# A change to a kernel

A Trainium2 kernel in raw Bass. Each change is traced through the code before it is run; then its result is given, and at the end why.

## The inputs

The reference program's inputs, by name, type and shape:

~~~text
x: float32 [3125, 128]
src: int32 [50000]
dst: int32 [50000]
edge_weight1: float32 [50000, 1]
L1_gnn_W: float32 [128, 128]
L1_gnn_att_src: float32 [4, 32]
L1_gnn_att_dst: float32 [4, 32]
L1_gnn_bias: float32 [128]
L1_gnn_gamma: float32 [128]
L1_gnn_beta: float32 [128]
L2_gnn_W_in: float32 [128, 128]
L2_gnn_b_in: float32 [128]
L2_gnn_Wq: float32 [2, 128, 128]
L2_gnn_bq: float32 [2, 128]
L2_gnn_Wk: float32 [2, 128, 128]
L2_gnn_bk: float32 [2, 128]
L2_gnn_Wv: float32 [2, 128, 128]
L2_gnn_bv: float32 [2, 128]
L2_gnn_We: float32 [2, 1, 128]
L2_gnn_Wskip: float32 [2, 128, 128]
L2_gnn_bskip: float32 [2, 128]
L2_gnn_Wbeta: float32 [2, 384, 1]
L2_gnn_bn_gamma: float32 [2, 128]
L2_gnn_bn_beta: float32 [2, 128]
L3_gnn_Wn: float32 [128, 128]
L3_gnn_bn: float32 [128]
L3_gnn_WQ: float32 [4, 128, 128]
L3_gnn_bQ: float32 [4, 128]
L3_gnn_WK: float32 [4, 128, 128]
L3_gnn_bK: float32 [4, 128]
L3_gnn_WV: float32 [4, 128, 128]
L3_gnn_bV: float32 [4, 128]
L3_gnn_WO: float32 [4, 128, 128]
L3_gnn_bO: float32 [4, 128]
L3_gnn_ln_g: float32 [4, 128]
L3_gnn_ln_b: float32 [4, 128]
L3_gnn_Wout: float32 [128, 128]
L3_gnn_bout: float32 [128]
~~~

## The kernel

This version passes the check below. Parts that the changes do not touch are left out, as marked.

~~~python
from contextlib import ExitStack
import concourse.bass as bass
from concourse import mybir
ALU = mybir.AluOpType
ACT = mybir.ActivationFunctionType
X = mybir.AxisListType.X
F32 = mybir.dt.float32
I32 = mybir.dt.int32
BF16 = mybir.dt.bfloat16
U8 = mybir.dt.uint8
P = 128
D = 128
HEADS = 4
RANKS = 4
RING = 4
RECORDS = 8
GROUP = 5
L1_LAYERS, L2_LAYERS, L3_LAYERS = 1, 2, 4
STEPS = 16
MASKED = 1e30
UNSET = -1e29
# ... lines 22 to 25 left out
RANK_VECTOR_TILES = 12
LN_VECTOR_TILES = 15
class Count:
    def __init__(self, sem, base=0):
        self.sem, self.base, self.n = sem, base, 0
    def did(self, instruction, by=1):
        instruction.then_inc(self.sem, by)
        self.n += by
        return self.n
    def need(self, engine, mark):
        if isinstance(self.base, int) and self.base + mark == 0:
            return
        engine.wait_ge(self.sem, self.base + mark)
def spread(ap, axis, n):
    shape = list(ap.shape)
    return ap.unsqueeze(axis).to_broadcast(shape[:axis] + [n] + shape[axis:])
def program(nc, a, out):
    N = a["x"].shape[0]
    E = a["src"].shape[0]
    T = -(-N // P)
    NP = T * P
    LAST = N - (T - 1) * P
    GROUPS = T // GROUP
# ... lines 49 to 51 left out
    IC = -(-(E // RANKS + T + E // (RANKS * P) + 3 * RECORDS) // P)
    ITEMS = P * IC
    C = D // HEADS
# ... lines 55 to 57 left out
    with ExitStack() as ctx:
        def sb(name, shape, dt=F32):
            return ctx.enter_context(nc.sbuf_tensor(name, shape, dt))
        def sem(name):
            return ctx.enter_context(nc.semaphore(name))
# ... lines 63 to 70 left out
        tables = [nc.dram_tensor(f"table{n}", [NP, w], F32).ap() for n, w in enumerate(row_width)]
        x_all = sb("x_all", [P, T, D])
        h_all = sb("h_all", [P, T, D])
        stage = sb("stage", [P, T * 512])
        acc = sb("acc", [P, T * HEADS * (C + 2)])
        ta = sb("ta", [P, T, D])
        tb = sb("tb", [P, T, D])
        rows = sb("rows", [P, RING, RANKS, 256])
        prod = sb("prod", [P, RANKS, D])
        pv = sb("pv", [P, RING, RANKS, HEADS * (C + 2)])
        slot = sb("slot", [P, RING, SLOT])
        sources = sb("sources", [P, RING, RANKS])
        ident = sb("ident", [P, P])
# ... lines 84 to 89 stand in the diff
        x_id = sb("x_id", [P, T], I32)
        run_max = sb("run_max", [P, T, HEADS])
        qe = sb("qe", [P, T, HEADS])
        s = sb("s", [P, RANKS + 1, HEADS])
        s_w = sb("s_w", [P, RANKS, HEADS])
        mx = sb("mx", [P, HEADS])
# ... lines 96 to 98 left out
        htile = sb("htile", [P, GROUP, D])
        hT = sb("hT", [P, GROUP, D])
        sm = sb("sm", [P, 12, T])
        eps_ln = sb("eps_ln", [P, 1])
        ln_stats = sb("ln_stats", [P, T, 6])
        ln_mv = sb("ln_mv", [P, T, 2])
        left = sb("left", [P, T])
        n_blk = sb("n_blk", [1, 4, T])
        n_blk_i = sb("n_blk_i", [1, 2, T], I32)
# ... lines 108 to 121 left out
        ps = ctx.enter_context(nc.psum_tensor("ps", [P, 8, 512], F32))
# ... lines 123 to 137 left out
        w_in = sb("w_in", [P, 4 * D])
        b_in = sb("b_in", [P, 4 * D])
        w_out = sb("w_out", [P, D])
        v_out = sb("v_out", [P, 3 * D])
# ... lines 142 to 148 left out
        def into_L3(l):
            return into_layer([a[f"L3_gnn_W{k}"][l] for k in ("K", "V", "Q")],
                              [a[f"L3_gnn_b{k}"][l] for k in ("K", "V", "Q")])
# ... lines 152 to 155 left out
        def out_of_L3(l):
            return [(w_out[:, :], a["L3_gnn_WO"][l])] + [
                (v_out[:, k * D:(k + 1) * D], a[f"L3_gnn_{n}"][l].partition_broadcast(P))
                for k, n in enumerate(("bO", "ln_g", "ln_b"))]
        params_in = Count(sem("params_in"))
        loaded = Count(sem("loaded"))
        x_gathered = Count(sem("x_gathered"))
        out_stored = Count(sem("out_stored"))
        stored = Count(sem("stored"))
        scattered = Count(sem("scattered"))
        vector_did = Count(sem("vector_did"))
        scalar_did = Count(sem("scalar_did"))
        tensor_did = Count(sem("tensor_did"))
        pool_did = Count(sem("pool_did"))
        hots_ready, hots_used = sem("hots_ready"), sem("hots_used")
# ... lines 171 to 176 stand in the diff
        scan_gathered = [[sem(f"scan_gathered{j}_{r}") for r in range(RANKS)] for j in range(2)]
        h_copied = sem("h_copied")
        scan_did, scan_free, scan_slots_free = sem("scan_did"), sem("scan_free"), sem("scan_slots_free")
        record_did = sem("record_did")
        sources_loaded = [sem(f"sources_loaded{j}") for j in range(RING)]
        slot_loaded = [sem(f"slot_loaded{j}") for j in range(RING)]
        rows_gathered_in = [[sem(f"rows_gathered{n}_{j}") for j in range(RING)] for n in range(1 + L2_LAYERS + L3_LAYERS)]
        pool_go, sync_go, vector_go, scalar_go = sem("pool_go"), sem("sync_go"), sem("vector_go"), sem("scalar_go")
        step_did = sem("step_did")
        shifted, exp_did, summed, ring_free = sem("shifted"), sem("exp_did"), sem("summed"), sem("ring_free")
        V, A, G, Q = nc.vector, nc.scalar, nc.gpsimd, nc.sync
        def vec_op(ins):
            vector_did.need(V, vector_did.did(ins))
        def act_op(ins):
            scalar_did.need(A, scalar_did.did(ins))
        def tiles(engine, quad):
            word = engine.value_load(tile_row.bitcast(I32)[0:1, bass.ds(quad, 1)], min_val=0, max_val=0x7FFFFFFF)
            return [engine.snap((word >> (8 * j)) & 31).with_bounds(min_val=0, max_val=T - 1) for j in range(4)]
        flat = lambda t3: t3.rearrange("p t d -> p (t d)")
# ... lines 196 to 241 left out
            def _(pool):
                pool_did.did(G.memset(src_e, 0))
                pool_did.did(G.memset(w_e, 0.0))
                pool_did.did(G.memset(dst_e, NULL_KEY))
                pool_did.did(G.iota(iota_i[:, :], [[1, P]], 0, 0))
                pool_did.did(G.iota(part_i[:, :], [[0, 1]], 0, 1))
                pool_did.did(G.memset(onesf[:, :], 1.0))
# ... lines 249 to 263 left out
        with nc.Block() as block:
# ... lines 265 to 279 left out
            def _(pe):
                nc.tensor.matmul(hist, zero_b, zero_b[:, 0:T], start=True, stop=False,
                                 skip_group_check=True).then_inc(hots_used, 2)
                with pe.Fori(0, EC // CHUNK // 2) as q:
                    for b in range(2):
# ... lines 285 to 288 left out
                        mm.then_inc(hots_used, 1)
# ... lines 290 to 292 left out
            def _(pool):
                for k in range(RANKS):
                    pool_did.did(G.tensor_copy(ebs.bitcast(I32)[:, :, k], src_e[:, k:k + EC]))
                    pool_did.did(G.tensor_copy(ebs[:, :, RANKS + k], w_e[:, k:k + EC]))
            @block.sync
            def _(sp):
                pool_did.need(sp, pool_did.n)
                stored.did(sp.dma_start(edge_rows.rearrange("(p e) k -> p (e k)", p=P),
                                        ebs.rearrange("p e k -> p (e k)")), 16)
                stored.need(sp, stored.n)
# ... lines 303 to 311 left out
            def _(pool):
                pool_did.did(G.iota(n_i[:, :], [[P, T]], 0, 1))
            @block.vector
            def _(dve):
                vec_op(V.tensor_copy(cnt, hist))
                pool_did.need(dve, pool_did.n)
                vec_op(V.tensor_copy(n_rev, n_i[:, :]))
                vec_op(V.tensor_scalar(n_rev, n_rev, -1.0, 4095.0, ALU.mult, ALU.add))
                vec_op(V.tensor_scalar(key, cnt, 4095.0, 4096.0, ALU.min, ALU.mult))
                vec_op(V.tensor_tensor(key, key, n_rev, ALU.add))
            @block.tensor
            def _(pe):
                vector_did.need(pe, vector_did.n)
                nc.tensor.matmul(ps[:, 1, 0:T], below[:, :], cnt, start=True, stop=True)
                nc.tensor.matmul(ps[:, 2, 0:T], onesf[:, :], cnt, start=True, stop=True)
                tensor_did.did(nc.tensor.transpose(ps[0:T, 3, 0:P], key, ident[:, :]))
            @block.scalar
            def _(act):
                tensor_did.need(act, tensor_did.n)
                scalar_did.did(A.copy(keyT[:, :], ps[0:T, 3, 0:P]))
            @block.sync
            def _(sp):
                scalar_did.need(sp, scalar_did.n)
                stored.did(sp.dma_start(key_row, keyT[:, :]), 16)
                stored.need(sp, stored.n)
                loaded.did(sp.dma_start(flat(ta[:, :, :]), key_row.rearrange("t p -> (t p)").partition_broadcast(P)), 16)
                loaded.need(sp, loaded.n)
        keys_ready = vector_did.n + 9
        with nc.Block() as block:
            @block.vector
            def _(dve):
# ... lines 343 to 356 left out
                rest = slice(RANK_VECTOR_TILES, T)
# ... lines 358 to 360 left out
            def _(act):
                vector_did.need(act, keys_ready)
                for t in range(RANK_VECTOR_TILES, T):
                    act_op(A.activation(flat(h_all[:, :, :]), flat(ta[:, :, :]), ACT.Sign, bias=sm[:, 5, t:t + 1],
                                        accum_out=pos[:, t:t + 1]))
            @block.gpsimd
            def _(pool):
                for t in range(T):
                    vector_did.need(pool, min(keys_ready + 2 * t + 2, vector_did.n))
                    scattered.did(G.indirect_dma_start(
                        out=ranked, out_offset=bass.IndirectOffsetOnAxis(ap=pos_i[:, t:t + 1], axis=0),
                        in_=rec[:, t, :], in_offset=None), 16)
            @block.sync
            def _(sp):
                scattered.need(sp, scattered.n)
                loaded.did(sp.dma_start(rec[:, :, :], ranked.rearrange("(t p) c -> p t c", p=P)), 16)
                loaded.need(sp, loaded.n)
        def vector_block(*steps):
            with nc.Block() as block:
                @block.vector
                def _(dve):
                    for step in steps:
                        vec_op(step())
# ... lines 384 to 386 left out
                def _(sp):
                    for dst, src in copies:
                        loaded.did(sp.dma_start(dst, src), 16)
                    loaded.need(sp, loaded.n)
# ... lines 391 to 398 left out
            def _(pe):
                tensor_did.did(nc.tensor.transpose(ps[0:T, 0, 0:P], node_deg[:, :], ident[:, :]))
            @block.vector
            def _(dve):
                tensor_did.need(dve, tensor_did.n)
                vec_op(V.tensor_reduce(maxT[:, :], ps[0:T, 0, 0:P], X, ALU.max))
        with nc.Block() as block:
            @block.tensor
            def _(pe):
                tensor_did.did(nc.tensor.transpose(ps[0:1, 1, 0:T], maxT[:, :], ident[0:T, 0:T]))
            @block.vector
            def _(dve):
                tensor_did.need(dve, tensor_did.n)
                row = lambda k: n_blk[:, k, :]
                vec_op(V.tensor_scalar(row(0), ps[0:1, 1, 0:T], float(RANKS - 1), None, ALU.add))
                vec_op(V.tensor_copy(n_blk_i[:, 0, :], row(0)))
                vec_op(V.tensor_scalar(n_blk_i[:, 1, :], n_blk_i[:, 0, :], 2, None, ALU.arith_shift_right))
                vec_op(V.tensor_copy(row(0), n_blk_i[:, 1, :]))
                vec_op(V.tensor_tensor_scan(row(2), onesf[0:1, 0:T], row(0), 0.0, ALU.mult, ALU.add))
                vec_op(V.tensor_tensor(row(1), row(2), row(0), ALU.subtract))
                vec_op(V.memset(row(3), 0.0))
# ... lines 420 to 432 stand in the diff
            @block.gpsimd
            def _(pool):
                pool_did.did(G.iota(item_i[:, :], [[1, IC]], 0, IC))
        with nc.Block() as block:
            @block.tensor
            def _(pe):
                tensor_did.did(nc.tensor.matmul(ps[:, 2, 0:4 * T], onesf[0:1, :], n_blk[:, :, :].rearrange("p k t -> p (k t)"),
                                                start=True, stop=True))
            @block.vector
            def _(dve):
# ... lines 443 to 445 left out
                blocks, before, upto = per_tile[:, 0, :], per_tile[:, 1, :], per_tile[:, 2, :]
# ... lines 447 to 478 left out
            def _(pool):
                for t in range(T):
                    x_gathered.did(G.indirect_dma_start(
                        out=x_all[:, t, :], out_offset=None, in_=a["x"],
                        in_offset=bass.IndirectOffsetOnAxis(ap=x_id[:, t:t + 1], axis=0)), 16)
                x_gathered.need(pool, x_gathered.n)
# ... lines 485 to 495 left out
        def layer_norm(dst, src, relu=False, gamma=None, beta=None, stats_at=None, factors_only=False):
            stats, mean_var, rstd, shift = ln_stats[:, :, :], ln_mv[:, :, :], sm[:, 0, :], sm[:, 1, :]
            with nc.Block() as block:
                @block.vector
                def _(dve):
                    if stats_at is None:
                        for t in range(T):
                            mark = vector_did.did(V.bn_stats(stats[:, t, :], src[:, t, :]))
                        vector_did.need(dve, mark)
                    else:
                        dve.wait_ge(stats_did, stats_at)
                    for t in range(T):
                        mark = vector_did.did(V.bn_aggr(mean_var[:, t, :], stats[:, t, :]))
# ... lines 509 to 532 left out
                def _(act):
# ... lines 534 to 538 left out
                    for t in range(LN_VECTOR_TILES, T):
                        scalar_did.did(A.activation(dst[:, t, :], src[:, t, :], ACT.Relu if relu else ACT.Identity,
                                                    bias=shift[:, t:t + 1], scale=rstd[:, t:t + 1]))
        layer_norm(None, x_all[:, :, :], factors_only=True)
        TW = row_width[0]
        table_rows = stage[:, 0:T * TW].rearrange("p (t d) -> p t d", d=TW)
        y2_all = sb("y2_all", [P, T])
        index_of = sb("index_of", [P, RECORDS], I32)
        record = sb("record", [P, RECORDS, SLOT])
        with nc.Block() as block:
# ... lines 549 to 560 stand in the diff
                    sp.sem_inc(record_stored[j], 16)
        with nc.Block() as block:
            @block.scalar
            def _(act):
                for t in range(T):
                    scalar_did.did(A.activation(h_all[:, t, :], x_all[:, t, :], ACT.Relu, bias=sm[:, 1, t:t + 1],
# ... lines 567 to 575 left out
            def _(dve):
                vec_op(V.memset(table_rows[:, :, D + 1:TW], 0.0))
                n = dve.value_load(counts[0:1, 1:2], min_val=1, max_val=ITEMS // RECORDS - 2)
                with dve.Fori(0, n) as q:
                    tile_of = tiles(dve, q * 2) + tiles(dve, q * 2 + 1)
                    for j in range(RECORDS):
# ... lines 582 to 586 left out
                        rest = left[:, bass.ds(t, 1)]
# ... lines 588 to 595 left out
            def _(pool):
                n = pool.value_load(counts[0:1, 1:2], min_val=1, max_val=ITEMS // RECORDS - 2)
                with pool.Fori(0, n) as q:
                    for j in range(RECORDS):
                        pool.wait_ge(record_did, q * (5 * RECORDS) + (5 * j + 2))
                        pool.sem_inc(pool_go, 1)
                        G.indirect_dma_start(
                            out=record[:, j, 0:2 * RANKS], out_offset=None, in_=edge_rows,
                            in_offset=bass.IndirectOffsetOnAxis(ap=index_of[:, j:j + 1], axis=0)
                        ).then_inc(record_gathered[j], 16)
            @block.sync
            def _(sp):
# ... lines 608 to 614 left out
                for j in range(RECORDS):
                    sp.wait_ge(record_stored[j], n * 16 + 16)
                    sp.sem_inc(sync_go, 1)
        projections, groups_added = [0], [0]
        ln_flat = ln_stats[:, :, :].rearrange("p t k -> p (t k)")
        def project(src, weight, bias, dst_of, cols, table=None, width=0, afterwards=(), plus=None,
                    dst=None, stats=False):
            added = groups_added[0]
            groups_added[0] += GROUPS if plus is not None else 0
            base = projections[0] * T
            projections[0] += 1
            with nc.Block() as block:
                @block.scalar
                def _(act):
                    with act.Fori(0, T // GROUP) as q:
                        A.copy(htile[:, :, :].rearrange("p k d -> p (k d)"),
                               src[:, bass.ds(q * (GROUP * D), GROUP * D)]).then_inc(staged_tile, 1)
                        act.wait_ge(transposed, q + (base // GROUP + 1))
                        act.wait_ge(projected, q * GROUP + (base + 1))
                        hT_flat = hT[:, :, :].rearrange("p k d -> p (k d)")
                        A.copy(hT_flat[:, 0:4 * D], ps[:, 5, :])
                        A.copy(hT_flat[:, 4 * D:GROUP * D], ps[:, 6, 0:D]).then_inc(turned, 1)
                @block.tensor
                def _(pe):
                    with pe.Fori(0, T // GROUP) as q:
                        pe.wait_ge(staged_tile, q + (base // GROUP + 1))
                        for k in range(GROUP):
                            mm = nc.tensor.transpose(ps[:, 5 + k // 4, (k % 4) * D:(k % 4) * D + D], htile[:, k, :], ident[:, :])
                        mm.then_inc(transposed, 1)
                        pe.wait_ge(turned, q + (base // GROUP + 1))
                        for k in range(GROUP):
                            pe.wait_ge(evacuated, q * GROUP + (base + k + 1))
# ... lines 647 to 649 left out
                def _(dve):
                    with dve.Fori(0, T // GROUP) as q:
                        for k in range(GROUP):
                            dve.wait_ge(projected, q * GROUP + (base + k + 2))
# ... lines 654 to 659 left out
                        if plus is not None:
                            group = bass.ds(q * (GROUP * D), GROUP * D)
                            dve.wait_ge(evacuated, q * GROUP + (base + 2 * GROUP))
                            V.tensor_tensor(plus[:, group], plus[:, group], dst[:, group], ALU.add).then_inc(group_added, 1)
                            if stats:
                                dve.wait_ge(group_added, q + (added + 1))
                                for k in range(GROUP):
                                    V.bn_stats(ln_flat[:, bass.ds(q * (GROUP * 6) + k * 6, 6)],
                                               plus[:, bass.ds(q * (GROUP * D) + k * D, D)]).then_inc(stats_did, 1)
                    for n, step in enumerate(afterwards):
                        if n == 0:
                            dve.wait_ge(evacuated, base + GROUP + T)
# ... lines 672 to 682 left out
                elif table is not None:
                    @block.gpsimd
                    def _(pool):
                        for t in range(T):
                            pool.wait_ge(evacuated, base + GROUP + t + 1)
                            scattered.did(G.indirect_dma_start(
                                out=table, out_offset=bass.IndirectOffsetOnAxis(ap=node_id[:, t:t + 1], axis=0),
                                in_=stage[:, t * width:t * width + table.shape[1]], in_offset=None), 16)
                        scattered.need(pool, scattered.n)
        def scatter(table, width, meanwhile=()):
            with nc.Block() as block:
                @block.vector
                def _(dve):
                    for step in meanwhile:
                        vec_op(step())
                @block.gpsimd
                def _(pool):
                    for t in range(T):
                        scattered.did(G.indirect_dma_start(
                            out=table, out_offset=bass.IndirectOffsetOnAxis(ap=node_id[:, t:t + 1], axis=0),
                            in_=stage[:, t * width:t * width + table.shape[1]], in_offset=None), 16)
                    scattered.need(pool, scattered.n)
# ... lines 705 to 726 left out
        STEP = MESSAGES + RANKS * 26
        scatter(tables[0], TW, (lambda: V.memset(u_all, 0.0), lambda: V.memset(state[:, :], 0.0)))
        with nc.Block() as block:
            @block.sync
            def _(sp):
                n = sp.value_load(counts[0:1, 2:3], min_val=2, max_val=ITEMS // 2 - 1)
                with sp.Fori(0, n) as q:
                    for j in range(2):
                        sp.wait_ge(scan_slots_free, q * 2 + (j + 1))
                        sp.sem_inc(sync_go, 1)
# ... lines 737 to 741 left out
            def _(pool):
                n = pool.value_load(counts[0:1, 2:3], min_val=2, max_val=ITEMS // 2 - 1)
                with pool.Fori(0, n) as q:
                    for j in range(2):
                        pool.wait_ge(scan_slots_in[j], q * (16 * GROUP) + 16 * GROUP)
                        for r in range(RANKS):
                            pool.wait_ge(scan_free, q * (2 * RANKS) + (j * RANKS + r + 1))
                            pool.sem_inc(pool_go, 1)
# ... lines 750 to 765 left out
            def _(dve):
# ... lines 767 to 769 left out
                class Messages:
                    def __init__(self, j, pair, g):
                        self.j, self.pair, self.part = j, pair, 0
                        self.y2 = spread(y2_all[:, bass.ds(g * GROUP, GROUP)], 1, RANKS)
                    def next(self, did):
# ... lines 775 to 828 left out
                        elif part == 13:
                            V.memset(e_t3[:, 0, 0:1], 0.0).then_inc(scan_slots_free, 1)
                        self.mark = did.n
                def totals(j, g, base, ahead):
# ... lines 833 to 843 left out
                    dve.wait_ge(scan_did, base)
                    m_u, m_st, m_t2 = 0, 0, 0
                    for r in range(RANKS):
# ... lines 847 to 901 left out
                        V.memset(r_hu[:, 0:1], 0.0).then_inc(scan_free, 1)
# ... lines 903 to 918 left out
                with dve.Fori(0, n) as q:
                    base = dve.snap(q * (2 * STEP) + (ready + STEP))
# ... lines 921 to 933 left out
            def _(dve):
                vec_op(V.tensor_tensor(ta[:, :, :], total_v, h_all[:, :, :], ALU.mult))
                vec_op(V.tensor_reduce(k5, ta[:, :, :], X, ALU.add))
                vec_op(V.tensor_scalar(k4, node_deg[:, :], 1.0, None, ALU.max))
                vec_op(V.reciprocal(k4, k4))
            @block.scalar
            def _(act):
                for t in range(T):
                    scalar_did.did(A.activation(tb[:, t, :], total_v[:, t, :], ACT.Square, accum_out=k6[:, t:t + 1]))
                scalar_did.need(act, scalar_did.n)
                scalar_did.did(A.activation(nrm, k6, ACT.Sqrt))
# ... lines 945 to 964 left out
            def _(act):
                scalar_did.did(A.activation(k1, k1, ACT.Ln))
# ... lines 967 to 974 left out
            def _(act):
                scalar_did.did(A.activation(k1, k1, ACT.Tanh))
        vector_block(
# ... lines 978 to 990 left out
            lambda: V.tensor_tensor(k5, k5, k1, ALU.mult),
            lambda: V.tensor_scalar(k2, y2_all[:, :], -1.0, 1.0, ALU.mult, ALU.add),
            lambda: V.tensor_tensor(k2, k2, k1, ALU.mult),
            lambda: V.tensor_tensor(k2, k2, ratio, ALU.mult),
            lambda: V.tensor_tensor(ta[:, :, :], h_all[:, :, :], spread(k5, 2, D), ALU.mult),
            lambda: V.tensor_tensor(x_all[:, :, :], x_all[:, :, :], ta[:, :, :], ALU.add),
# ... lines 997 to 1003 stand in the diff
            Ch = D // heads
            extra = 2 if kind == "weighted" else 1
            W = heads * (Ch + extra)
# ... lines 1007 to 1012 stand in the diff
                    for dst, src in loads:
                        params_in.did(sp.dma_start(dst, src), 16)
                    n = sp.value_load(counts[0:1, 0:1], min_val=2, max_val=ITEMS // RING - 2)
                    before = sp.snap(n * phase)
                    steps_before = sp.snap(n * (phase * RING * STEPS) + (phase * STEPS + 1))
                    with sp.Fori(0, n) as q:
                        for j in range(RING):
                            item = slots[bass.ds(q * RING + j, 1), :, :].rearrange("o p k -> p (o k)")
                            sp.wait_ge(step_did, steps_before + q * (RING * STEPS) + (j * STEPS + 1))
                            sp.dma_start(sources[:, j, :], item[:, 0:RANKS]).then_inc(sources_loaded[j], 16)
                            sp.wait_ge(ring_free, before * RING + q * RING + (j + 1))
                            sp.dma_start(slot[:, j, RANKS:3 * RANKS], item[:, RANKS:3 * RANKS]).then_inc(slot_loaded[j], 16)
                    params_in.need(sp, params_in.n)
                @block.gpsimd
# ... lines 1027 to 1033 stand in the diff
                            pool.sem_inc(pool_go, 1)
                            for r in range(RANKS):
                                G.indirect_dma_start(
# ... lines 1037 to 1063 stand in the diff
                    before = dve.snap(n * phase)
                    steps_before = dve.snap(n * (phase * RING * STEPS) + ((phase + RING) * STEPS + 1))
                    def scale_sums(did, t, j):
                        sums = acc[:, bass.ds(t * (HEADS * (C + 2)), W)].rearrange("p (h c) -> p h c", h=heads)
                        return did.did(V.tensor_tensor(sums, sums, spread(alpha[:, j, 0:heads], 2, Ch + extra), ALU.mult))
                    def add_item(did, t, j, scaled, last=False):
                        sums = acc[:, bass.ds(t * (HEADS * (C + 2)), W)]
                        did.need(dve, scaled)
                        did.did(V.tensor_tensor(sums, sums, ps[:, j % 2, 0:W], ALU.add), by=STEPS - did.n if last else 1)
                    def step(quad, k, t, t_old=None):
                        first = t_old is None
                        did = Count(step_did, dve.snap(steps_before + quad * (RING * STEPS) + k * STEPS))
                        number = dve.snap(before * RING + quad * RING)
                        def op(ins):
                            did.need(dve, did.did(ins))
                        SM, S, NM = s[:, :, 0:heads], s[:, 0:RANKS, 0:heads], new_max[:, 0:heads]
                        state_m = run_max[:, :, :].rearrange("p t h -> p (t h)")[:, bass.ds(t * HEADS, heads)]
                        row = rows[:, k, :, :]
                        dve.wait_ge(step_did, did.base)
                        dve.wait_ge(rows_gathered[k], quad * (16 * RANKS) + 16 * RANKS)
                        dve.wait_ge(slot_loaded[k], (before + quad) * 16 + 16)
# ... lines 1085 to 1111 left out
                        V.tensor_tensor(dif[:, k, :, 0:heads], SM, spread(NM, 1, RANKS + 1), ALU.subtract).then_inc(shifted, 1)
                        did.did(V.tensor_tensor(state_m, NM, NM, ALU.max))
                        if not first:
                            dve.wait_ge(summed, number + k)
# ... lines 1116 to 1122 left out
                                        spread(out4[:, :, :, Ch], 3, Ch), ALU.mult).then_inc(ring_free, 1)
                        if not first:
                            add_item(did, t_old, (k - 1) % RING, scaled, last=True)
                        else:
                            V.memset(mx[:, 0:1], 0.0).then_inc(step_did, STEPS - did.n)
                    here = tiles(dve, 0)
# ... lines 1129 to 1140 stand in the diff
                    dve.wait_ge(summed, dve.snap((before + n) * RING))
                    add_item(did, t, RING - 1, scale_sums(did, t, RING - 1))
                    did.need(dve, did.n)
                    V.memset(mx[:, 0:1], 0.0).then_inc(step_did, STEPS - did.n)
        heads_of = lambda t3: t3.rearrange("p t (h c) -> p t h c", h=HEADS)
        def sums_of(heads, extra):
            Ch = D // heads
            view = acc[:, :].rearrange("p (t w) -> p t w", t=T)[:, :, 0:heads * (Ch + extra)]
            return view.rearrange("p t (h c) -> p t h c", h=heads)
        def add_to_x(what):
            vector_block(lambda: V.tensor_tensor(x_all[:, :, :], x_all[:, :, :], what, ALU.add))
        clear_sums = (lambda: V.memset(acc[:, :], 0.0),
                      lambda: V.memset(run_max[:, :, :], UNSET))
        def node_sum(src):
            with nc.Block() as block:
                @block.tensor
                def _(pe):
                    nc.tensor.matmul(ps[:, 0, 0:D], valid[:, :], src[:, T - 1, :], start=True, stop=False)
                    with pe.Fori(0, GROUPS - 1) as q:
                        for k in range(GROUP):
                            nc.tensor.matmul(ps[:, 0, 0:D], onesf[:, :], flat(src)[:, bass.ds(q * (GROUP * D) + k * D, D)],
                                             start=False, stop=False)
# ... lines 1163 to 1168 stand in the diff
        hw = table_rows[:, :, 0:D]
        a_src = table_rows[:, :, D:TW]
        sums = sums_of(HEADS, 1)
        vector_block(
            lambda: V.tensor_tensor(ta[:, :, :], hw, spread(vec["att_src"][:, :], 1, T), ALU.mult),
            lambda: V.tensor_reduce(a_src, heads_of(ta[:, :, :]), X, ALU.add))
        scatter(tables[1], TW, (
            lambda: V.tensor_tensor(ta[:, :, :], hw, spread(vec["att_dst"][:, :], 1, T), ALU.mult),
# ... lines 1177 to 1193 left out
        a_tile = lambda t: flat(ta[:, :, :])[:, bass.ds(t * D, D)]
# ... lines 1195 to 1197 left out
        sums = sums_of(HEADS, 2)
        for l in range(L2_LAYERS):
# ... lines 1200 to 1206 left out
            project(flat(h_all[:, :, :]), w_in[:, :], b_in[:, :],
                    lambda t: stage[:, bass.ds(t * W2, W2)], W2, table=tables[2 + l], width=W2,
                    afterwards=clear_sums + (
# ... lines 1210 to 1229 left out
                def _(act):
                    scalar_did.did(A.activation(gate, gate, ACT.Exp, scale=-1.0))
# ... lines 1232 to 1245 left out
                def _(act):
                    scalar_did.did(A.activation(col[:, 3, :], ps[:, 0, 0:D], ACT.Sqrt, bias=eps_ln[:, 0:1], scale=1.0 / N))
            vector_block(
                lambda: V.reciprocal(col[:, 3, :], col[:, 3, :]),
                lambda: V.tensor_tensor(col[:, 3, :], col[:, 3, :], v_gate[:, l, 3 * D:4 * D], ALU.mult),
                lambda: V.tensor_tensor(ta[:, :, :], ta[:, :, :], spread(col[:, 3, :], 1, T), ALU.mult),
                lambda: V.tensor_tensor(ta[:, :, :], ta[:, :, :], spread(v_gate[:, l, 4 * D:5 * D], 1, T), ALU.add),
                lambda: V.scalar_tensor_tensor(out=h_all[:, :, :], in0=ta[:, :, :], scalar=0.0, in1=h_all[:, :, :],
                                               op0=ALU.max, op1=ALU.add))
# ... lines 1255 to 1276 stand in the diff
    f"L2_gnn_{n}" for n in ("W_in", "b_in", "Wq", "bq", "Wk", "bk", "Wv", "bv", "We", "Wskip", "bskip", "Wbeta",
                            "bn_gamma", "bn_beta")] + [
    f"L3_gnn_{n}" for n in ("Wn", "bn", "WQ", "bQ", "WK", "bK", "WV", "bV", "WO", "bO", "ln_g", "ln_b", "Wout", "bout")]
def kernel(**inputs):
    import numpy as _np
    import concourse.bacc as _bacc
# ... lines 1283 to 1290 left out
    shape = tuple(inputs["x"].shape)
# ... lines 1292 to 1295 left out
~~~

## The check

Each version is built for the chip and then run in the instruction-level simulator with its race detector on. The run must end, and the outputs must be finite and agree with the reference within bounds. A version can fail by a data race, a semaphore race, a deadlock, NaN or inf, wrong values, a read of memory that it has not written, or a refusal by the build. The simulator fills memory that was never written with NaN and refuses most reads of bytes that still belong to an earlier tile. The race detector takes semaphore waits and drains, with what follows from them, as order. Queue order serves between TensorE's matmuls and transposes, except in the row-tile case below; on another engine it does not order a compute instruction's write after an earlier compute instruction's read, whatever the distance. It also counts as data races, when nothing orders them, two engines on one PSUM bank and 32-partition quadrant, reads included; two matmuls from different row tiles of one tiling mode into one bank and quadrant; and two Pool instructions in which different Q7 cores both read or both write the same 16 partitions, the cores being counted from each operand's start partition. A wait on an engine's compute instruction covers its earlier compute instructions. Most reads of SBUF or PSUM bytes last written under another tensor's name are refused, padding included.

## Change 1, to the kernel above

~~~diff
--- before.py
+++ after.py
@@ -84,6 +84,7 @@
         onesf = sb("onesf", [P, P])
         tile_row = sb("tile_row", [1, ITEMS], U8)
         counts = sb("counts", [1, 4], I32)
+        quads = sb("quads", [1, GROUPS + 1], I32)
         node_id = sb("node_id", [P, T], I32)
         node_start = sb("node_start", [P, T])
         node_deg = sb("node_deg", [P, T])
@@ -171,6 +172,7 @@
         transposed, turned, staged_tile = sem("transposed"), sem("turned"), sem("staged_tile")
         projected, evacuated, group_added = sem("projected"), sem("evacuated"), sem("group_added")
         stats_did = sem("stats_did")
+        finish_vector, finish_scalar, finish_tensor = sem("finish_vector"), sem("finish_scalar"), sem("finish_tensor")
         record_stored = [sem(f"record_stored{j}") for j in range(RECORDS)]
         record_gathered = [sem(f"record_gathered{j}") for j in range(RECORDS)]
         scan_slots_in = [sem(f"scan_slots_in{j}") for j in range(2)]
@@ -420,13 +422,17 @@
                 vec_op(V.tensor_reduce(n_blk[:, 3, 0:GROUPS], row(0).rearrange("p (g k) -> p g k", k=GROUP), X, ALU.max))
                 vec_op(V.tensor_tensor_scan(n_blk[:, 3, GROUPS:2 * GROUPS], onesf[0:1, 0:GROUPS],
                                             n_blk[:, 3, 0:GROUPS], 0.0, ALU.mult, ALU.add))
-                vec_op(V.tensor_copy(n_blk_i[:, 0, 0:1], n_blk[:, 2, T - 1:T]))
-                vec_op(V.tensor_scalar(n_blk_i[:, 0, 1:2], n_blk[:, 2, T - 1:T], float(RING - 1), None, ALU.add))
+                vec_op(V.tensor_copy(n_blk_i[:, 0, 0:GROUPS], row(2).rearrange("p (g k) -> p g k", k=GROUP)[:, :, GROUP - 1]))
+                vec_op(V.tensor_scalar(quads[:, 1:GROUPS + 1], n_blk_i[:, 0, 0:GROUPS], 2, None, ALU.arith_shift_right))
+                vec_op(V.tensor_scalar(quads[:, 1:GROUPS + 1], quads[:, 1:GROUPS + 1], 1.0, None, ALU.add))
+                vec_op(V.memset(quads[:, 0:1], 1))
+                for g in range(GROUPS):
+                    vec_op(V.scalar_tensor_tensor(out=quads[:, g + 1:g + 2], in0=quads[:, g:g + 1], scalar=1.0,
+                                                  in1=quads[:, g + 1:g + 2], op0=ALU.add, op1=ALU.max))
+                vec_op(V.tensor_copy(counts[:, 0:1], quads[:, GROUPS:GROUPS + 1]))
+                vec_op(V.tensor_scalar(n_blk_i[:, 0, 0:1], counts[:, 0:1], 1.0, None, ALU.add))
                 vec_op(V.tensor_scalar(n_blk_i[:, 0, 2:3], n_blk[:, 3, 2 * GROUPS - 1:2 * GROUPS], 1.0, None, ALU.add))
-                vec_op(V.tensor_scalar(counts[:, 0:1], n_blk_i[:, 0, 1:2], 2, None, ALU.arith_shift_right))
-                vec_op(V.tensor_scalar(counts[:, 1:2], n_blk_i[:, 0, 0:1], 3, None, ALU.arith_shift_right))
-                vec_op(V.tensor_scalar(counts[:, 0:1], counts[:, 0:1], 2.0, None, ALU.max))
-                vec_op(V.tensor_scalar(counts[:, 1:2], counts[:, 1:2], 1.0, None, ALU.add))
+                vec_op(V.tensor_scalar(counts[:, 1:2], n_blk_i[:, 0, 0:1], 1, None, ALU.arith_shift_right))
                 vec_op(V.tensor_scalar(counts[:, 2:3], n_blk_i[:, 0, 2:3], 1, None, ALU.arith_shift_right))
                 vec_op(V.tensor_scalar(counts[:, 2:3], counts[:, 2:3], 2.0, None, ALU.max))
                 vec_op(V.tensor_scalar(counts[:, 3:4], counts[:, 2:3], -1.0, None, ALU.add))
@@ -549,12 +555,16 @@
             @block.vector
             def _(dve):
                 for first, credit in ((record_did, 1), (scan_did, 1), (step_did, RING * STEPS + 1), (ring_free, RING),
-                                      (scan_free, 2 * RANKS), (scan_slots_free, 2)):
+                                      (scan_free, 2 * RANKS), (scan_slots_free, 2), (finish_vector, 1)):
                     V.sem_inc(first, credit)
             @block.tensor
             def _(pe):
                 nc.tensor.sem_inc(evacuated, GROUP)
                 nc.tensor.sem_inc(projected, 1)
+                nc.tensor.sem_inc(finish_tensor, 1)
+            @block.scalar
+            def _(act):
+                A.sem_inc(finish_scalar, 1)
             @block.sync
             def _(sp):
                 for j in range(RECORDS):
@@ -997,7 +1007,7 @@
             lambda: V.tensor_tensor(ta[:, :, :], total_v, spread(k2, 2, D), ALU.mult),
             lambda: V.tensor_tensor(x_all[:, :, :], x_all[:, :, :], ta[:, :, :], ALU.add))
         phase_no = [0]
-        def attention(table, width, heads, kind, loads, att_dst=None):
+        def attention(table, width, heads, kind, loads, att_dst=None, finish=None):
             phase = phase_no[0]
             phase_no[0] += 1
             rows_gathered = rows_gathered_in[phase]
@@ -1007,6 +1017,19 @@
             value0 = 0 if kind == "added" else D
             scale = 1.0 if kind == "added" else float(Ch) ** -0.5
             q_col = 2 * D
+            def over_quads(engine, n, quad, end, first=0):
+                if finish is None:
+                    with engine.Fori(first, n) as q:
+                        quad(q)
+                    return
+                if first == 0:
+                    quad(0)
+                with engine.Fori(0, GROUPS) as g:
+                    low = engine.value_load(quads[0:1, bass.ds(g, 1)], min_val=1, max_val=ITEMS // RING - 3)
+                    high = engine.value_load(quads[0:1, bass.ds(g + 1, 1)], min_val=2, max_val=ITEMS // RING - 2)
+                    with engine.Fori(low, high) as q:
+                        quad(q)
+                    end(g, high)
             with nc.Block() as block:
                 @block.sync
                 def _(sp):
@@ -1027,7 +1050,7 @@
                 def _(pool):
                     n = pool.value_load(counts[0:1, 0:1], min_val=2, max_val=ITEMS // RING - 2)
                     before = pool.snap(n * phase)
-                    with pool.Fori(0, n) as q:
+                    def quad(q):
                         for j in range(RING):
                             pool.wait_ge(sources_loaded[j], before * 16 + q * 16 + 16)
                             pool.wait_ge(ring_free, before * RING + q * RING + (j + 1))
@@ -1037,27 +1060,43 @@
                                     out=rows[:, j, r, 0:table.shape[1]], out_offset=None, in_=table,
                                     in_offset=bass.IndirectOffsetOnAxis(ap=sources[:, j, r:r + 1].bitcast(I32), axis=0)
                                 ).then_inc(rows_gathered[j], 16)
+                    if finish is None:
+                        with pool.Fori(0, n) as q:
+                            quad(q)
+                    else:
+                        low = 0
+                        for g in range(GROUPS):
+                            high = pool.value_load(quads[0:1, g + 1:g + 2], min_val=2, max_val=ITEMS // RING - 2)
+                            with pool.Fori(low, high) as q:
+                                quad(q)
+                            if g > 0:
+                                finish.scatter(pool, g - 1)
+                            low = high
+                        finish.scatter(pool, GROUPS - 1)
+                        finish.wait_scattered(pool)
                 @block.scalar
                 def _(act):
                     n = act.value_load(counts[0:1, 0:1], min_val=2, max_val=ITEMS // RING - 2)
                     before = act.snap(n * phase)
-                    with act.Fori(0, n) as q:
+                    def quad(q):
                         for j in range(RING):
                             act.wait_ge(shifted, before * RING + q * RING + (j + 1))
                             weights = pv[:, j, :, 0:W].rearrange("p r (h c) -> p r h c", h=heads)[:, :, :, Ch]
                             A.activation(weights, dif[:, j, 0:RANKS, 0:heads], ACT.Exp)
                             A.activation(alpha[:, j, 0:heads], dif[:, j, RANKS, 0:heads], ACT.Exp).then_inc(exp_did, 1)
+                    over_quads(act, n, quad, lambda g, high: finish.scalar(g))
                 @block.tensor
                 def _(pe):
                     n = pe.value_load(counts[0:1, 0:1], min_val=2, max_val=ITEMS // RING - 2)
                     before = pe.snap(n * phase)
-                    with pe.Fori(0, n) as q:
+                    def quad(q):
                         for j in range(RING):
                             pe.wait_ge(ring_free, before * RING + q * RING + (RING + j + 1))
                             for r in range(RANKS):
                                 mm = nc.tensor.matmul(ps[:, j % 2, 0:W], ident[:, :], pv[:, j, r, 0:W],
                                                       start=(r == 0), stop=(r == RANKS - 1))
                             mm.then_inc(summed, 1)
+                    over_quads(pe, n, quad, lambda g, high: finish.tensor(g))
                 @block.vector
                 def _(dve):
                     n = dve.value_load(counts[0:1, 0:1], min_val=2, max_val=ITEMS // RING - 2)
@@ -1129,12 +1168,16 @@
                     step(0, 0, here[0])
                     for k in range(1, RING):
                         step(0, k, here[k], here[k - 1])
-                    with dve.Fori(1, n) as q:
+                    def quad(q):
                         t_before = tiles(dve, q - 1)[RING - 1]
                         here = tiles(dve, q)
                         step(q, 0, here[0], t_before)
                         for k in range(1, RING):
                             step(q, k, here[k], here[k - 1])
+                    def end(g, high):
+                        dve.wait_ge(step_did, dve.snap(steps_before + high * (RING * STEPS)))
+                        finish.vector(g)
+                    over_quads(dve, n, quad, end, first=1)
                     did = Count(step_did, dve.snap(steps_before + n * (RING * STEPS)))
                     t = tiles(dve, n - 1)[RING - 1]
                     dve.wait_ge(step_did, did.base)
@@ -1163,6 +1206,120 @@
                     for t in range(T - GROUP, T - 1):
                         mm = nc.tensor.matmul(ps[:, 0, 0:D], onesf[:, :], src[:, t, :], start=False, stop=(t == T - 2))
                     tensor_did.did(mm)
+        zero_col = sb("zero_col", [P, 1])
+        group_x = sb("group_x", [P, GROUP, D])
+        finished = [0]
+        class Finish:
+            VECTOR, SCALAR, TENSOR = 34, 4, 8
+            def __init__(self, width, table, sums_flat, mark):
+                self.width, self.table, self.mark = width, table, mark
+                self.base, self.last = finished[0], table is None
+                finished[0] += GROUPS
+                self.scattered_before = scattered.n
+            def starts(self, engine, g):
+                return [engine.snap(g * n + (self.base * n + 1)) if not isinstance(g, int) else (g + self.base) * n + 1
+                        for n in (self.VECTOR, self.SCALAR, self.TENSOR)]
+            def vector(self, g):
+                dve = nc.vector
+                v0, s0, t0 = self.starts(dve, g)
+                did = Count(finish_vector, v0)
+                W = HEADS * (C + 2)
+                group_sums = acc[:, bass.ds(g * (GROUP * W), GROUP * W)]
+                rest = group_sums.rearrange("p (k w) -> p k w", k=GROUP)
+                h_group = flat(h_all[:, :, :])[:, bass.ds(g * (GROUP * D), GROUP * D)].rearrange("p (k d) -> p k d", k=GROUP)
+                den, rstd, shift = sm[:, 0, 0:GROUP], sm[:, 1, 0:GROUP], sm[:, 2, 0:GROUP]
+                def op(ins):
+                    did.need(dve, did.did(ins))
+                dve.wait_ge(finish_vector, v0)
+                params_in.need(dve, self.mark)
+                op(V.tensor_scalar(den, rest[:, :, D], 1e-30, None, ALU.max))
+                op(V.reciprocal(den, den))
+                op(V.tensor_tensor(htile[:, :, :], rest[:, :, 0:D], spread(den, 2, D), ALU.mult))
+                dve.wait_ge(finish_tensor, t0 + 2)
+                did.did(V.tensor_tensor(group_x[:, 0:4, :], ps[:, 2, :].rearrange("p (k d) -> p k d", d=D),
+                                        spread(v_out[:, 0:D], 1, 4), ALU.add))
+                op(V.tensor_tensor(group_x[:, 4, :], ps[:, 3, 0:D], v_out[:, 0:D], ALU.add))
+                op(V.tensor_tensor(group_x[:, :, :], group_x[:, :, :], h_group, ALU.add))
+                for k in range(GROUP):
+                    did.did(V.bn_stats(ln_stats[:, k, :], group_x[:, k, :]))
+                did.need(dve, did.n)
+                V.sem_inc(vector_go, 1)
+                for k in range(GROUP):
+                    did.did(V.bn_aggr(ln_mv[:, k, :], ln_stats[:, k, :]))
+                dve.wait_ge(finish_scalar, s0 + 2)
+                op(V.reciprocal(rstd, rstd))
+                op(V.scalar_tensor_tensor(out=shift, in0=ln_mv[:, 0:GROUP, 0], scalar=-1.0, in1=rstd, op0=ALU.mult, op1=ALU.mult))
+                for k in range(GROUP):
+                    did.did(V.tensor_scalar(group_x[:, k, :], group_x[:, k, :], rstd[:, k:k + 1], shift[:, k:k + 1],
+                                            ALU.mult, ALU.add))
+                did.need(dve, did.n)
+                op(V.tensor_tensor(group_x[:, :, :], group_x[:, :, :], spread(v_out[:, D:2 * D], 1, GROUP), ALU.mult))
+                op(V.tensor_tensor(htile[:, :, :], group_x[:, :, :], spread(v_out[:, 2 * D:3 * D], 1, GROUP), ALU.add))
+                assert did.n == 25
+                if not self.last:
+                    did.did(V.tensor_scalar(group_sums, zero_col[:, 0:1].to_broadcast([P, GROUP * W]), 0.0, None, ALU.add))
+                    did.did(V.tensor_scalar(run_max[:, :, :].rearrange("p t h -> p (t h)")[:, bass.ds(g * (GROUP * HEADS), GROUP * HEADS)],
+                                            zero_col[:, 0:1].to_broadcast([P, GROUP * HEADS]), UNSET, None, ALU.add))
+                    for k in range(GROUP):
+                        dve.wait_ge(finish_tensor, t0 + (4 + k))
+                        did.did(V.tensor_tensor(stage[:, bass.ds(g * (GROUP * self.width) + k * self.width, self.width)],
+                                                ps[:, self.BANKS[k], 0:self.width], b_in[:, 0:self.width], ALU.add))
+                dve.wait_ge(finish_scalar, s0 + 3)
+                did.did(V.memset(den[:, 0:1], 0.0), by=self.VECTOR - did.n)
+            BANKS = (2, 3, 4, 7, 5)
+            def scalar(self, g):
+                act = nc.scalar
+                v0, s0, t0 = self.starts(act, g)
+                hT_flat = hT[:, :, :].rearrange("p k d -> p (k d)")
+                def turn(inc):
+                    A.copy(hT_flat[:, 0:4 * D], ps[:, 5, :])
+                    A.copy(hT_flat[:, 4 * D:GROUP * D], ps[:, 6, 0:D]).then_inc(finish_scalar, inc)
+                act.wait_ge(finish_tensor, t0 + 1)
+                turn(1)
+                act.wait_ge(finish_vector, v0 + 16)
+                A.activation(sm[:, 1, 0:GROUP], ln_mv[:, 0:GROUP, 1], ACT.Sqrt, bias=eps_ln[:, 0:1]).then_inc(finish_scalar, 1)
+                act.wait_ge(finish_vector, v0 + 25)
+                act.sem_inc(scalar_go, 1)
+                A.copy(flat(h_all[:, :, :])[:, bass.ds(g * (GROUP * D), GROUP * D)], htile[:, :, :].rearrange("p k d -> p (k d)")
+                       ).then_inc(finish_scalar, 1 if not self.last else 2)
+                if not self.last:
+                    act.wait_ge(finish_tensor, t0 + 3)
+                    turn(1)
+            def tensor(self, g):
+                pe = nc.tensor
+                v0, s0, t0 = self.starts(pe, g)
+                def transposes():
+                    for k in range(GROUP):
+                        mm = nc.tensor.transpose(ps[:, 5 + k // 4, (k % 4) * D:(k % 4) * D + D], htile[:, k, :], ident[:, :])
+                    mm.then_inc(finish_tensor, 1)
+                params_in.need(pe, self.mark)
+                pe.wait_ge(finish_vector, v0 + 3)
+                transposes()
+                pe.wait_ge(finish_scalar, s0 + 1)
+                for k in range(GROUP):
+                    mm = nc.tensor.matmul(ps[:, 2 + k // 4, (k % 4) * D:(k % 4) * D + D], hT[:, k, :], w_out[:, :],
+                                          start=True, stop=True)
+                mm.then_inc(finish_tensor, 1 if not self.last else self.TENSOR - 1)
+                if not self.last:
+                    pe.wait_ge(finish_vector, v0 + 25)
+                    transposes()
+                    pe.wait_ge(finish_scalar, s0 + 4)
+                    for k in range(GROUP):
+                        nc.tensor.matmul(ps[:, self.BANKS[k], 0:self.width], hT[:, k, :], w_in[:, 0:self.width],
+                                         start=True, stop=True).then_inc(finish_tensor, 1)
+            def scatter(self, pool, g):
+                if self.last:
+                    return
+                v0, s0, t0 = self.starts(pool, g)
+                for k in range(GROUP):
+                    t = g * GROUP + k
+                    pool.wait_ge(finish_vector, v0 + 27 + k + 1)
+                    scattered.did(G.indirect_dma_start(
+                        out=self.table, out_offset=bass.IndirectOffsetOnAxis(ap=node_id[:, t:t + 1], axis=0),
+                        in_=stage[:, t * self.width:(t + 1) * self.width], in_offset=None), 16)
+            def wait_scattered(self, pool):
+                if not self.last:
+                    scattered.need(pool, scattered.n)
         layer_norm(h_all[:, :, :], x_all[:, :, :], relu=True)
         project(flat(h_all[:, :, :]), w["L1"][:, :], None, lambda t: stage[:, bass.ds(t * TW, D)], D)
         att_d = sb("att_d", [P, T, HEADS])
@@ -1255,22 +1412,16 @@
         add_to_x(h_all[:, :, :])
         layer_norm(h_all[:, :, :], x_all[:, :, :], relu=True)
         project(flat(h_all[:, :, :]), w["Wn"][:, :], vec["bn"][:, :], h_tile, D)
-        sums = sums_of(1, 1)
+        W3 = 3 * D
+        first_table = 2 + L2_LAYERS
+        project(flat(h_all[:, :, :]), w_in[:, 0:W3], b_in[:, 0:W3], lambda t: stage[:, bass.ds(t * W3, W3)], W3,
+                table=tables[first_table], width=W3,
+                afterwards=clear_sums + (lambda: V.memset(zero_col[:, :], 0.0),))
         for l in range(L3_LAYERS):
-            W3 = 3 * D
-            n_table = 2 + L2_LAYERS + l
-            project(flat(h_all[:, :, :]), w_in[:, 0:3 * D], b_in[:, 0:3 * D],
-                    lambda t: stage[:, bass.ds(t * W3, W3)], W3, table=tables[n_table], width=W3,
-                    afterwards=clear_sums)
-            attention(tables[n_table], W3, 1, "plain", out_of_L3(l) + (into_L3(l + 1) if l + 1 < L3_LAYERS else []))
-            vector_block(
-                lambda: V.tensor_scalar(sm[:, 0, :], sums[:, :, 0, D], 1e-30, None, ALU.max),
-                lambda: V.reciprocal(sm[:, 0, :], sm[:, 0, :]),
-                lambda: V.tensor_tensor(ta[:, :, :], sums[:, :, 0, 0:D], spread(sm[:, 0, :], 2, D), ALU.mult))
-            project(flat(ta[:, :, :]), w_out[:, :], v_out[:, 0:D], a_tile, D,
-                    plus=flat(h_all[:, :, :]), dst=flat(ta[:, :, :]), stats=True)
-            layer_norm(h_all[:, :, :], h_all[:, :, :], gamma=v_out[:, D:2 * D], beta=v_out[:, 2 * D:3 * D],
-                       stats_at=(l + 1) * T)
+            last = l + 1 == L3_LAYERS
+            loads = out_of_L3(l) + ([] if last else into_L3(l + 1))
+            end = Finish(W3, None if last else tables[first_table + l + 1], None, params_in.n + 16 * len(loads))
+            attention(tables[first_table + l], W3, 1, "plain", loads, finish=end)
         project(flat(h_all[:, :, :]), w["Wout"][:, :], vec["bout"][:, :], a_tile, D, table=out,
                 plus=flat(x_all[:, :, :]), dst=flat(ta[:, :, :]))
 _INS = ["x", "src", "dst", "edge_weight1"] + [f"L1_gnn_{n}" for n in ("W", "att_src", "att_dst", "bias", "gamma", "beta")] + [
~~~

### Trace

1. Hunks in order.
 - New `quads` [1, GROUPS+1] I32.
 - New semaphores `finish_vector`, `finish_scalar`, `finish_tensor`.
 - Counts: `quads` is derived from `row(2)`; `counts[0]`, `counts[1]` and `n_blk_i` are recomputed.
 - Starting credit of 1 on each finish semaphore.
 - `attention` takes `finish`; `over_quads` splits the ring loop by group on ACT, PE and DVE; Pool has its own split, with scatters.
 - DVE `end` waits on `step_did`, then runs `finish.vector`.
 - New `zero_col`, `group_x` and class `Finish`: `acc`, `run_max`, `stage`, `htile`, `hT`, `sm` rows 0 to 2, `ln_stats`, `ln_mv`, `h_all`, PSUM banks 2, 3, 4, 5, 6, 7.
 - L3 loop: per-layer project, normalising and layer norm are removed; one project before the loop.

2. Counts. `quads[g+1]` starts as `(upto >> 2) + 1` and is then max'd with `quads[g] + 1`, with `quads[0] = 1`. For upto = 7 the result is 2: quads 0 and 1, items 0 to 7. For upto = 8 it is 3. In every case 4*high - 1 >= upto, so real items of the group end at or before 4*high - 2. `n_blk_i[:, 0, 2:3]` is overwritten only after the shift has read it, and each op is a `vec_op` with its own wait. `counts[1] = (n+1) >> 1` gives 8*counts[1] >= 4n items. This agrees with the ring.

3. Does `end` finish a group before its last item is added? Each step adds the previous item (`add_item(did, t_old, ...)`), so after quad high-1 item 4*high-1 is still pending. By step 2 that item is never in group g, unless it is padding. `dve.wait_ge(step_did, steps_before + high * (RING * STEPS))` covers all adds through 4*high-2, along with reads of `run_max` and of queries. The sums are complete.

4. Loop trips. For ACT and PE, `quad(0)` runs first, then quads[0]=1 up to quads[1], and so on; every trip has low < high. DVE runs quad 0 explicitly and passes `first=1`. Pool starts with low = 0. All visit quads 0 to n-1 once, matching sync's `Fori(0, n)`.

5. Vector counts, v0 = 34*(g+base)+1, credit 1. Three ops make 3; PE waits v0+3. Bias adds and residual make 6, bn_stats 11, bn_aggr 16 (ACT waits v0+16), reciprocal and shift 18, five scalings 23, gamma and beta 25: the assert holds. Clears are 26 and 27, stage rows 28 to 32, and the last memset adds 2 for 34. In the last layer it adds 9. Pool waits v0+28+k, the stage row it sends.

6. Scalar: turn 1, Sqrt 2, h copy 3, second turn 4; last layer 1+1+2 = 4. Tensor: 1, 2, 3, then five matmuls to 8; last layer 1+7. DVE waits t0+2, s0+2, t0+4+k, s0+3 are all reachable. Could Pool stall this? It gathers group g+1 before scattering g, needing only `ring_free`; DVE's finish never waits on a scatter. No cycle is seen.

7. PSUM. Message sums use `ps[:, j % 2]`, banks 0 and 1. First transposes fill 5 and 6; ACT reads them and raises s0+1, which PE awaits. Output projection fills 2 and 3; DVE reads before count 25, and PE waits v0+25 before reusing them. Bank 5 as fifth projection output follows `s0 + 4`, after the second turn. The next group's transposes wait v0+3 of that group, behind all earlier DVE reads. Widths are 384 of 512 columns. The banks are separated.

8. SBUF handoffs. `hT` is rewritten at t0+3, after the first projection matmuls. `htile` is rewritten at op 25 after t0+2, and in the next group after t0+4 and s0+3. ACT writes `h_all` after v0+25. `zero_col` is set in `afterwards` before any L3 attention block. Parameters: `mark = params_in.n + 16*len(loads)` equals the count after sync's loads; DVE and PE wait for it, and ACT follows through them.

9. Do the clears at 26 and 27 have a waiter on DVE? After `did.did(V.tensor_scalar(group_sums, ...))` the DVE waits are `finish_tensor t0+4+k` and `finish_scalar s0+3`. PE's and ACT's side of those waits only v0+25, so neither covers 26. For a middle group the next `finish_vector` wait on the next v0 covers 26, and intervening steps touch other groups' tiles.

10. The last group has no such next wait. After `over_quads`, DVE runs `t = tiles(dve, n - 1)[RING - 1]`, then `dve.wait_ge(step_did, did.base)`, whose count was reached before finish began, and `dve.wait_ge(summed, ...)`, which PE raised before `finish.tensor(GROUPS-1)`. Then `scale_sums(did, t, RING - 1)` reads and writes `acc` at tile t. By step 2 item 4n-1 is padding. The lines that fill `tile_row` are left out; `tiles` bounds values to T-1, and cumulative counting makes T-1 the natural tile for items past the end. T-1 lies in group GROUPS-1, so this touches bytes clear 26 writes.

11. Would DVE's queue close that? The Trainium skill's VectorE page states that the drain does not make a same-engine read-after-write safe without a semaphore, though one intervening op was measured to remove the stale read. The check's detector takes waits and drains as order, and here five stage adds and a memset intervene without any wait covering 26. With tile T-1 the clear and `scale_sums` are unordered, in layers 0, 1 and 2. Were padding tile 0 instead, later groups' v0 waits would cover its clear.

12. Values, for completeness. A masked item contributes exp(-1e30 + 1e29) = 0, and alpha was computed before the clear, so adding into cleared sums leaves zero. Layer output matches the removed sequence: normalise, project, bias, residual, norm, gamma, beta. No value fault is found. Registers for nested loops and `snap`s grow; the Trainium skill does not say the limit.

13. Weighing: semaphore arithmetic, banks and quad boundaries hold. The one open access is clear 26 of the last group against the trailing `scale_sums`, dependent on the unseen padding tile but independent of timing. The forecast is a data race on `acc`, first met at the end of the first L3 attention.

Verdict before the run: it fails with a data race (chance of passing: 33 in 100).

### Result

The version failed with a data race.

~~~text
RaceCondition: Single-core race (core 0)
WRITE(table5) without proper synchronization with prior op WRITE(table5) that updates scattered to 2416, but this WRITE only waited on scattered >= 2400. Both are SDMA packets (numbered per (queue, engine) ring, over the whole run, in the order their producers registered them): prior is packet #2392 on SWDGE queue 0 (qPoolDynamic) engine 0; current is packet #2396 on SWDGE queue 0 (qPoolDynamic) engine 3: different SDMA engines of one queue, and nothing but a waited semaphore orders packets across engines. Remedy: wait the earlier DMA's semaphore before issuing the later one, or keep every pac [cut]
Prior Instruction I-9325 :  PL DMACopy out=[dt.float32@table5_set:[[256, 3200], [1, 256]]] in=[dt.float32@stage_set:[[12800, 128], [1, 384]], dt.int32@node_id_set:[[25, 128], [1, 1]], R[Pool_last_index_9323]] queue=qPoolDynamic mode=Copy oob_is_err=True cce_op=AluOpType.bypass single_packet=False ant_dge_precooked=False  update:S[scattered]+=16
Current Instruction I-9325 :  PL DMACopy out=[dt.float32@table5_set:[[256, 3200], [1, 256]]] in=[dt.float32@stage_set:[[12800, 128], [1, 384]], dt.int32@node_id_set:[[25, 128], [1, 1]], R[Pool_last_index_9323]] queue=qPoolDynamic mode=Copy oob_is_err=True cce_op=AluOpType.bypass single_packet=False ant_dge_precooked=False  update:S[scattered]+=16
~~~

## Trying a fix

The message sets a write of `table5` against another write of `table5`, packet #2392 on engine 0 against #2396 on engine 3, both from instruction I-9325; its remedy is cut. The destination rows are 256 floats (`[[256, 3200], [1, 256]]`), but the source is `[1, 384]`. `Finish.scatter`, added by the change, passes `stage[:, t * self.width:(t + 1) * self.width]` with `W3 = 3 * D`, so each row runs 128 floats into the next. One DMA thus writes bytes twice, with no wait possible between. The other printed scatters stop at `table.shape[1]`. The source must be cut to the table's width; widening the table would store unused queries. Separately, clear 26 of the last group has no wait before `scale_sums` (steps 9 and 10), a likely second race.

~~~diff
--- before.py
+++ after.py
@@ -1267,4 +1267,5 @@
                 dve.wait_ge(finish_scalar, s0 + 3)
                 did.did(V.memset(den[:, 0:1], 0.0), by=self.VECTOR - did.n)
+                did.need(dve, did.n)
             BANKS = (2, 3, 4, 7, 5)
             def scalar(self, g):
@@ -1317,5 +1318,5 @@
                     scattered.did(G.indirect_dma_start(
                         out=self.table, out_offset=bass.IndirectOffsetOnAxis(ap=node_id[:, t:t + 1], axis=0),
-                        in_=stage[:, t * self.width:(t + 1) * self.width], in_offset=None), 16)
+                        in_=stage[:, t * self.width:t * self.width + self.table.shape[1]], in_offset=None), 16)
             def wait_scattered(self, pool):
                 if not self.last:
~~~

Each scatter now sends 256 floats per row, keys and values, so no row reaches its neighbour; queries stay in `stage`. The added wait is for `v0 + 34`, which DVE's own memset has just brought about, so it cannot block, and it covers clears 26 and 27 before the trailing item. No count or space changes. The remaining risk is a fault that this early stop hid, in later groups or layers, or in rows that `node_id` might repeat. Chance of passing: 76 in 100.

The patched version passed the check.

The pass confirms that the 256-float slice removes the overlap on table5: a cure that takes back no part of the change. The patched version was not run on a chip. The added `did.need` was not tested alone; it may order more than needed, as the padding tile is in left-out lines. "The other printed scatters stop at `table.shape[1]`" is false for the ranking scatter, which sends `rec[:, t, :]`.

## Why change 1 failed

The rule is in the message: only a waited semaphore orders packets across engines. The Trainium skill's DMA page adds that no wait can go between two writes of one DMA that name the same element. Before the change, `project` sliced to `table.shape[1]` and kept the rows apart. If the chip copies what the message shows, Q columns would land over a neighbour's K columns, so a chip would be harmed too (not run).

The trace in hindsight. The outcome was reached by a wrong cause. No step compared the scatter's source width with the table's. Step 5 stopped at "Pool waits v0+28+k, the stage row it sends", which is a true count. Step 6's "needing only `ring_free`" is false, without bearing on this failure: Pool's `quad` also waits on `sources_loaded[j]`.

Step 12, "No value fault is found", overlooks rows that overwrite each other. Step 13, "The one open access is clear 26 of the last group", is false: the overlapping rows were open too. Its forecast of a race on `acc`, "first met at the end of the first L3 attention", is false: the report is on table5, at the 151st scatter on `scattered`.

Step 9's finding that the `finish_tensor` and `finish_scalar` waits do not cover clear 26 holds. Steps 10 and 11 rested on the unseen padding tile, and no run settles that doubt: the first stopped on table5, and the patched version waits for the clears before the trailing `scale_sums`.

To carry over. When a rewritten indirect scatter takes its source slice from a staging width instead of `table.shape[1]`, compare the source elements per index with the destination row. `rows` being 256 wide already bounded the table below 384.
